# A change to a kernel

A Trainium2 kernel in raw Bass for eight cores. Each change is traced through the code before it is run; then its result is given, and at the end why.

## The reference

~~~python
import numpy as np
import jax
import jax.numpy as jnp
def _softmax(x, axis=-1):
    return jax.nn.softmax(x, axis=axis)
def _gelu(x):
    return jax.nn.gelu(x, approximate=True)
def _silu(x):
    return jax.nn.silu(x)
def _sigmoid(x):
    return jax.nn.sigmoid(x)
def _layernorm(x, axis=-1, eps=1e-5):
    m = jnp.mean(x, axis=axis, keepdims=True)
    v = jnp.var(x, axis=axis, keepdims=True)
    return (x - m) / jnp.sqrt(v + eps)
def _scatter_add(tgt, idx, src, axis=0):
    return tgt.at[idx].add(src)
def _segment_sum(src, seg, n):
    return jax.ops.segment_sum(src, seg, n)
kernel_name = 'mk_seq_preln_d1_jaxref_1024_16c090'
def setup_inputs(seed: int = 0):
    np.random.seed(seed)
    _w = jnp.asarray
    def _L0_attn_setup():
        import jax, jax.numpy as jnp
        import numpy as np
        HEADS = 16
        def fenwick_mask(T):
            m = np.zeros((T, T), dtype=bool)
            for i in range(T):
                j = i + 1
                while j <= T:
                    m[i, j - 1] = True
                    j += j & -j
                step = 1
                while i - step >= 0:
                    m[i, i - step] = True
                    step *= 2
            m &= np.tril(np.ones((T, T), dtype=bool))
            return jnp.asarray(m)
        key = jax.random.key(seed)
        ks = jax.random.split(key, 4)
        B, T, C = (2, 2048, 1024)
        x = jax.random.normal(ks[0], (B, T, C), dtype=jnp.float32)
        W_qkv = jax.random.normal(ks[1], (C, 3 * C), dtype=jnp.float32) * C ** (-0.5)
        b_qkv = jnp.zeros((3 * C,), dtype=jnp.float32)
        W_proj = jax.random.normal(ks[2], (C, C), dtype=jnp.float32) * C ** (-0.5)
        b_proj = jnp.zeros((C,), dtype=jnp.float32)
        return {'x': x, 'W_qkv': W_qkv, 'b_qkv': b_qkv, 'W_proj': W_proj, 'b_proj': b_proj}
    _L0_attn_in = _L0_attn_setup()
    def _L0_ffn_setup():
        import jax, jax.numpy as jnp
        import numpy as np
        D_MODEL = 1024
        M = 64
        INNER = 16
        key = jax.random.key(seed)
        ks = jax.random.split(key, 9)
        def init(k, shape, fan_in):
            bound = 1.0 / np.sqrt(fan_in)
            return jax.random.uniform(k, shape, jnp.float32, -bound, bound)
        x = jax.random.normal(ks[0], (16, 4096, D_MODEL), dtype=jnp.float32)
        Win = init(ks[1], (D_MODEL, M), D_MODEL)
        bin_ = init(ks[2], (M,), D_MODEL)
        W1 = init(ks[3], (M, INNER), 1)
        b1 = init(ks[4], (M, INNER), 1)
        W2 = init(ks[5], (M, INNER), INNER)
        b2 = init(ks[6], (M,), INNER)
        Wout = init(ks[7], (M, D_MODEL), M)
        bout = init(ks[8], (D_MODEL,), M)
        return {'x': x, 'Win': Win, 'bin_': bin_, 'W1': W1, 'b1': b1, 'W2': W2, 'b2': b2, 'Wout': Wout, 'bout': bout}
    _L0_ffn_in = _L0_ffn_setup()
    _d = {
        "L0_attn_x": _L0_attn_in["x"],
        "L0_attn_W_qkv": _L0_attn_in["W_qkv"],
        "L0_attn_b_qkv": _L0_attn_in["b_qkv"],
        "L0_attn_W_proj": _L0_attn_in["W_proj"],
        "L0_attn_b_proj": _L0_attn_in["b_proj"],
        "L0_ffn_Win": _L0_ffn_in["Win"],
        "L0_ffn_bin_": _L0_ffn_in["bin_"],
        "L0_ffn_W1": _L0_ffn_in["W1"],
        "L0_ffn_b1": _L0_ffn_in["b1"],
        "L0_ffn_W2": _L0_ffn_in["W2"],
        "L0_ffn_b2": _L0_ffn_in["b2"],
        "L0_ffn_Wout": _L0_ffn_in["Wout"],
        "L0_ffn_bout": _L0_ffn_in["bout"],
    }
    _x0 = _d["L0_attn_x"]
    _d["L0_attn_x"] = jax.random.normal(jax.random.fold_in(jax.random.key(seed), 1), (16, 2048, 1024), dtype=_x0.dtype)
    del _x0
    return _d
def reference(L0_attn_x, L0_attn_W_qkv, L0_attn_b_qkv, L0_attn_W_proj, L0_attn_b_proj, L0_ffn_Win, L0_ffn_bin_, L0_ffn_W1, L0_ffn_b1, L0_ffn_W2, L0_ffn_b2, L0_ffn_Wout, L0_ffn_bout):
    def _L0_attn_ref(x, W_qkv, b_qkv, W_proj, b_proj):
        import jax, jax.numpy as jnp
        import numpy as np
        HEADS = 16
        def fenwick_mask(T):
            m = np.zeros((T, T), dtype=bool)
            for i in range(T):
                j = i + 1
                while j <= T:
                    m[i, j - 1] = True
                    j += j & -j
                step = 1
                while i - step >= 0:
                    m[i, i - step] = True
                    step *= 2
            m &= np.tril(np.ones((T, T), dtype=bool))
            return jnp.asarray(m)
        B, T, C = x.shape
        H = HEADS
        Dh = C // H
        scale = Dh ** (-0.5)
        qkv = (x @ W_qkv + b_qkv).reshape(B, T, 3, H, Dh)
        qkv = jnp.transpose(qkv, (2, 0, 3, 1, 4))
        q, k, v = (qkv[0], qkv[1], qkv[2])
        attn = jnp.einsum('bhtd,bhsd->bhts', q, k) * scale
        mask = fenwick_mask(T)
        attn = jnp.where(mask[None, None], attn, -jnp.inf)
        attn = jax.nn.softmax(attn, axis=-1)
        out = jnp.einsum('bhts,bhsd->bhtd', attn, v)
        out = jnp.transpose(out, (0, 2, 1, 3)).reshape(B, T, C)
        return out @ W_proj + b_proj
    def _L0_ffn_ref(x, Win, bin_, W1, b1, W2, b2, Wout, bout):
        import jax, jax.numpy as jnp
        import numpy as np
        D_MODEL = 1024
        M = 64
        INNER = 16
        s = jnp.einsum('btd,dm->btm', x, Win) + bin_
        h = jax.nn.relu(s[..., None] * W1 + b1)
        g = jnp.einsum('btmh,mh->btm', h, W2) + b2
        out = jnp.einsum('btm,md->btd', g, Wout) + bout
        return out
    x = L0_attn_x
    x = x + _L0_attn_ref(_layernorm(x, axis=-1), L0_attn_W_qkv, L0_attn_b_qkv, L0_attn_W_proj, L0_attn_b_proj)
    x = x + _L0_ffn_ref(_layernorm(x, axis=-1), L0_ffn_Win, L0_ffn_bin_, L0_ffn_W1, L0_ffn_b1, L0_ffn_W2, L0_ffn_b2, L0_ffn_Wout, L0_ffn_bout)
    return x
~~~

## The kernel

This version passes the check below. Parts that the changes do not touch are left out, as marked.

~~~python
import contextlib
import numpy as np
import concourse.bass as bass
import concourse.mybir as mybir
from concourse.bass_utils import run_bass_kernel_spmd
F32 = mybir.dt.float32
BF16 = mybir.dt.bfloat16
AF = mybir.ActivationFunctionType
OP = mybir.AluOpType
T, CH, BPC, NCORE = 2048, 256, 2, 8
C, H = 1024, 16
TPC = CH // 128
NCH = T // CH
NDC = C // 128
NIDX = BPC * NCH
NTL = NIDX * TPC
# ... lines 17 to 33 left out
        while i - step >= 0:
            m[i, i - step] = True
            step *= 2
    m &= np.tril(np.ones((t, t), dtype=bool))
    return m
def qg_of(t):
    return t % (NCH * TPC)
def far_of(t):
    return [o for o in FAR if qg_of(t) * 128 >= o]
FARS = [sum(len(far_of(u)) for u in range(t)) for t in range(NTL + 1)]
# ... lines 44 to 51 stand in the diff
                 ("WO", z, 3), ("K", a, 0), ("PJ", b, 2), ("PJ", b, 3), ("K", a, 1), ("K", a, 2), ("K", a, 3),
                 ("V", a, 0), ("WI", b, 0), ("V", a, 1), ("V", a, 2), ("PJ", n, 0),
                 ("PJ", n, 1), ("W2", b, 0), ("V", a, 3)]
        late = [("V", NIDX - 1, 2), ("V", NIDX - 1, 3)] + [("K", 2, j) for j in range(4)]
        if n == 1:
            order = order[:14] + [("V", 2, 0), ("V", 2, 1), ("V", 2, 2), ("WI", 0, 0), ("V", 2, 3), ("PJ", 1, 0), ("PJ", 1, 1),
                                  ("W2", 0, 0)]
        jobs += [j for j in order if 0 <= j[1] < NIDX and j not in late]
    z = NIDX - 1
    jobs += [("WO", z - 2, 0), ("WO", z - 2, 1), ("V", z, 2), ("WO", z - 2, 2), ("V", z, 3), ("WO", z - 2, 3)]
    jobs += [("PJ", z - 1, 2), ("PJ", z - 1, 3), ("PJ", z, 0), ("PJ", z, 1), ("WI", z - 1, 0), ("PJ", z, 2), ("PJ", z, 3)]
    jobs += [("W2", z - 1, 0), ("WI", z, 0), ("WO", z - 1, 3), ("WI", z, 1), ("W2", z, 0), ("WO", z, 0), ("WO", z, 1)]
    jobs += [("W2", z, 1), ("WO", z, 2), ("WO", z, 3)]
    return jobs
JOBS = pool_jobs()
JOBNO = {j: k for k, j in enumerate(JOBS)}
def build_program():
# ... lines 69 to 83 left out
    def sbt(n, w, dt, p=128):
        return st.enter_context(nc.sbuf_tensor(n, [p, w], dt))
    def sem(n):
        return st.enter_context(nc.semaphore("m_" + n))
    def view(t, off, *dims):
        return bass.AP(t, off, [[t.shape[1], 128], *[list(d) for d in dims]])
    with st:
# ... lines 91 to 107 left out
        xn1 = sbt("s_xn1", TPC * C, BF16)
        xn2 = sbt("s_xn2", TPC * C, BF16)
        xT = sbt("s_xT", 2 * NDC * CH, BF16)
        xT2 = sbt("s_xT2", NDC * CH, BF16)
# ... lines 112 to 129 left out
        po = st.enter_context(nc.psum_tensor("p_o", [128, 3 * 512], F32))
        psc = [st.enter_context(nc.psum_tensor(f"p_sc{k}", [128, 512], F32)) for k in range(2)]
        pool3 = [st.enter_context(nc.psum_tensor(f"p_job{k}", [128, 512], F32)) for k in range(3)]
        BQ, BK, BV, BIN, B1, W1, W2C, B2 = 0, 8, 16, 24, 25, 33, 41, 49
        m_col, m_sm = sem("columns_in"), sem("bproj_in")
        m_id, m_eye, m_mk = sem("ident_in"), sem("eye_in"), sem("mask_in")
        m_wq, m_wk, m_wv = [[sem(f"{n}_in{p}") for p in range(4)] for n in ("wq", "wk", "wv")]
        m_wp = sem("wproj_in")
        m_wf, m_wu = sem("win_in"), sem("wout_in")
        m_dx = [[sem(f"x_in{k}{i}") for i in range(TPC)] for k in range(XR)]
        m_dy = [[sem(f"y_out{k}{i}") for i in range(TPC)] for k in range(XR)]
        m_x1t, m_x2t = [sem(f"xT_in{i}") for i in range(TPC)], [sem(f"xT2_in{i}") for i in range(TPC)]
        m_ott = sem("oT_in")
        m_x1, m_q, m_k, m_v = sem("x1"), sem("q"), sem("k"), sem("v")
        m_sc, m_pv, m_fs, m_fa = sem("scores"), sem("pv"), sem("far_scores"), sem("far_added")
# ... lines 145 to 150 stand in the diff
        m_gt, m_gtr = sem("g_tokens_copied"), sem("g_transposed")
        m_wie, m_h, m_w2e = sem("s_copied"), sem("hidden"), sem("g_copied")
        m_const, m_w2x, m_bvt, m_bpd = sem("const"), sem("w2_expanded"), sem("bv_columns"), sem("bproj_summed")
        m_bs1, m_mv1, m_n1 = sem("ln1_bn"), sem("ln1_mv"), sem("ln1_norm")
        m_bs2, m_mv2, m_n2 = sem("ln2_bn"), sem("ln2_mv"), sem("ln2_norm")
        m_ke, m_pad, m_e = sem("k_copied"), sem("q_padded"), sem("far_qk")
        m_qz = [sem(f"q_padded_in{i}") for i in range(TPC)]
        m_mask, m_rc, m_on = sem("masked"), sem("o_recip"), sem("o_norm")
        m_r1, m_r2 = sem("resid1"), sem("resid2")
        m_ltr, m_lta, m_ltd, m_hd = sem("last_tr"), sem("last_act"), sem("last_dve"), sem("hidden_dve")
        m_xb, m_fv = sem("x_bias"), sem("far_values")
# ... lines 162 to 169 left out
            return xbuf[:, o:o + 512]
        def vslot(t):
            return (t % (RING * TPC)) * VA_W
        def far_set(t, j, w0, w):
            if t < NTL - 3 or t % 2 == 0:
                return tmp[:, j * VA_W + w0:j * VA_W + w0 + w]
            if t == NTL - 3:
                return (bpb[:, :].bitcast(BF16), xn1, xT)[j][:, w0:w0 + w]
            return qT[:, w0:w0 + w] if j == 2 else ebuf[:, j * VA_W + w0:j * VA_W + w0 + w]
        def kcol(dc, t):
# ... lines 180 to 185 stand in the diff
                return m_r1, 4 * c + j + 1
            if k == "BP":
                return m_bpd, j + 1
            s, per = {"X1": (m_x1e, 2), "V": (m_ve, 4), "WI": (m_wie, 1),
                      "W2": (m_w2e, 1), "WO": (m_r2, 4)}[k]
            return s, per * c + j + 1
        def x1t(c):
            return (xT2, 0) if c == 2 else (xT, (c % 2) * NDC * CH)
        def x2t(c):
            return (xT, 0) if c == 0 else (xT2, 0)
        def first_banks(k, c):
            if k == "X1":
                return [pool3[0], pool3[1]] if c == 0 else [psc[1], po[:, 0:512]]
            if k in ("Q", "K") and c == 0:
                return [*pool3, psc[0]]
            if (k in ("Q", "K") and c == 1) or (k, c) == ("V", 0):
                return [*[po[:, b * 512:(b + 1) * 512] for b in range(3)], psc[1]][:3 if k == "V" else 4]
            return []
        def bank_of(k, c, j):
            if j < len(first_banks(k, c)):
                return first_banks(k, c)[j]
            if k == "WO" and c == NIDX - 2 and j < 3:
                return po[:, j * 512:(j + 1) * 512]
            return pool3[JOBNO[(k, c, j)] % 3]
        block = st.enter_context(nc.Block())
        @block.sync
        def _(sp):
# ... lines 213 to 220 left out
                sp.wait_ge(m_r2, 4 * c + 2 * i + 2)
                sp.dma_start(dram(d_y, c, i), x_tile(c, i)).then_inc(m_dy[c % XR][i], 16)
            for i in range(TPC):
                load_x(0, i)
            sp.dma_start(col[:, :], d_col).then_inc(m_col, 16)
            for i in range(TPC):
                load_x(1, i)
            sp.wait_ge(m_wq[3], 16)
            for i in range(TPC):
                load_x(2, i)
# ... lines 231 to 237 stand in the diff
                t, o = x1t(c)
                sp.dma_start_transpose(view(t, o + i * 128, (CH, NDC), (1, 128)),
                                       xn1[:, i * C:(i + 1) * C]).then_inc(m_x1t[i], 16)
            def x2_t(c, i):
                sp.wait_ge(m_n2, 2 * c + i + 1)
                if c > 1:
                    sp.wait_ge(m_wi, c)
                else:
                    sp.wait_ge(m_v, 4 + 8 * c)
                t, o = x2t(c)
                sp.dma_start_transpose(view(t, o + i * 128, (CH, NDC), (1, 128)),
                                       xn2[:, i * C:(i + 1) * C]).then_inc(m_x2t[i], 16)
            def o_t(t):
                sp.wait_ge(m_on, t + 1)
                if t:
                    sp.wait_ge(m_pj, 2 * t)
                sp.dma_start_transpose(view(oT, 0, (128, NDC), (1, 128)), obuf[:, 0:C]).then_inc(m_ott, 16)
            def pad_q(c, i):
                z0 = i * NDC * 256
                sp.wait_ge(m_qe, 8 * c + 8)
                sp.wait_ge(m_sc, 8 * (TPC * (c - 1) + i + 1))
                for k in range(2):
                    p = slice(64 * k, 64 * k + 64)
# ... lines 261 to 268 stand in the diff
                    x2_t(n - 1, 0)
                if prev2:
                    store_y(n - 2, 0)
                if prev:
                    o_t(TPC * n - 1)
                if prev2 and n - 2 + XR < NIDX:
                    load_x(n - 2 + XR, 0)
                if prev2:
                    store_y(n - 2, 1)
                if prev2 and n - 2 + XR < NIDX:
# ... lines 279 to 283 left out
                for i in range(TPC):
                    if n == 0:
                        load_x(3, i)
                    elif ahead:
                        x1_t(n + 2, i)
                pad_q(n + 1, 1)
            z = NIDX - 1
# ... lines 291 to 295 left out
            sp.dma_start_transpose(view(tmp, 0, (128, NDC), (1, 128)), obuf[:, 0:C]).then_inc(m_ott, 16)
# ... lines 297 to 305 left out
            for k in range(XR):
                for i in range(TPC):
                    last = 16 if (k, i) == (z % XR, 1) else 0
                    sp.wait_ge(m_dy[k][i], 16 * (NIDX // XR) + last)
        @block.gpsimd
        def _(pool):
# ... lines 312 to 325 left out
            for p in range(4):
                qkv_part(2, p, m_wv[p])
# ... lines 328 to 331 left out
                pool.wait_ge(m_n1, 2 * c + i + 1)
                for g in range(4):
                    xq = x_half(TPC * c + i, g // 2)[:, (g % 2) * 256:(g % 2) * 256 + 256]
                    pool.tensor_add(xq, xq, bpb[:, g * 256:(g + 1) * 256]).then_inc(m_xb)
            def far_values(t):
                offs = far_of(t)
                for j, o in enumerate(offs):
                    if j == 0:
                        pool.wait_ge(m_fx, FART[t + 1])
                        if t == NTL - 3:
# ... lines 342 to 348 stand in the diff
                            for i in range(TPC):
                                pool.wait_ge(m_qz[i], 32 * (NIDX - 1))
                        elif FART[t]:
                            pool.wait_ge(m_fa, FART[t])
                    v0 = vslot(t - o // 128)
                    for g in range(4):
                        w0 = g * 4 * SLOT
                        pool.tensor_mul(far_set(t, j, w0, 4 * SLOT), vaug[:, v0 + w0:v0 + w0 + 4 * SLOT],
                                        view(sct, (t % TPC) * 48 + j * 16 + 4 * g, (1, 4), (0, SLOT))).then_inc(m_fv)
                if len(offs) == 3 and t < NTL - 2:
# ... lines 359 to 366 left out
            for n in range(NIDX):
# ... lines 368 to 372 left out
                if n and n + 2 < NIDX:
                    for i in range(TPC):
                        add_bias(2 * n if n < 3 else n + 2, i)
        @block.vector
        def _(dve):
            def ln1_stats(c, i):
                dve.wait_ge(m_dx[c % XR][i], 16 * (c // XR + 1))
                for g in range(2):
                    dve.bn_stats(bs1[:, 12 * i + 6 * g:12 * i + 6 * g + 6],
                                 x_half(TPC * c + i, g)).then_inc(m_bs1)
                dve.wait_ge(m_bs1, 4 * c + 2 * i + 2)
# ... lines 384 to 393 stand in the diff
                z0 = i * NDC * 256
                dve.wait_ge(m_qe, 8)
                for k in range(2):
                    p = slice(64 * k, 64 * k + 64)
                    dst = qZ[p, z0:z0 + NDC * 256].rearrange("p (d z q) -> p d z q", d=NDC, z=2)[:, :, k, :]
                    src = qT[p, :].rearrange("p (d i q) -> p d i q", d=NDC, i=TPC)[:, :, i, :]
                    op = dve.tensor_copy(dst, src)
                op.then_inc(m_pad)
            def far_qk(t, j):
                offs = far_of(t)
# ... lines 404 to 410 left out
                dve.tensor_mul(view(ebuf, (e % 3) * C, (128, NDC), (1, 128)),
                               view(qT, (t % TPC) * 128, (CH, NDC), (1, 128)),
                               view(kT, kcol(0, u), (RING * CH, NDC), (1, 128))).then_inc(m_e)
# ... lines 414 to 418 left out
            def o_norm(t):
# ... lines 420 to 422 left out
                dve.reciprocal(view(rec, 0, (6, 3), (1, 6)), view(po, 64, (512, 3), (SLOT, 6))).then_inc(m_rc)
# ... lines 424 to 426 left out
                dve.tensor_tensor(view(obuf, 0, (384, 3), (64, 6), (1, 64)),
                                  view(po, 0, (512, 3), (SLOT, 6), (1, 64)),
                                  view(rec, 0, (6, 3), (1, 6), (0, 64)), OP.mult).then_inc(m_on)
            def resid1(t, g):
# ... lines 431 to 434 left out
                dve.tensor_tensor(x_half(t, g), bank_of("PJ", c, 2 * i + g)[:, :], x_half(t, g),
# ... lines 436 to 448 left out
            def resid2(c, j):
                dve.wait_ge(m_wo, 4 * c + j + 1)
                h = x_half(TPC * c + j // 2, j % 2)
                dve.tensor_tensor(h, bank_of("WO", c, j)[:, :], h, OP.add).then_inc(m_r2)
# ... lines 453 to 464 left out
            dve.memset(view(vaug, 64, (SLOT, RING * TPC * H), (1, 1)), 1.0)
            dve.memset(view(vaug, 65, (SLOT, RING * TPC * H), (1, 1)), 0.0).then_inc(m_const)
            for i in range(TPC):
                ln1_stats(1, i)
            for i in range(TPC):
                ln1_norm(1, i)
            dve.memset(qZ[:, :], 0.0).then_inc(m_const)
            dve.wait_ge(m_col, 16)
            dve.tensor_copy(view(hid, 0, (128, NDC), (1, 128)), view(col, BV, (1, NDC), (0, 128))).then_inc(m_bvt)
            dve.wait_ge(m_const, 4)
            pad_first(0)
            pad_first(1)
            for i in range(TPC):
# ... lines 478 to 483 stand in the diff
                prev, prev2 = n >= 1, n >= 2
                for s in range(16):
                    if s == 2 and prev:
                        o_norm(TPC * n - 1)
                    if s == 10:
                        o_norm(TPC * n)
                    if s == 4 and n == 0:
                        dve.wait_ge(m_ve, 3)
                        dve.memset(view(po, 1024 + 4 * SLOT, (1, 2 * SLOT)), 1.0).then_inc(m_const)
                    mask_p(16 * n + s)
# ... lines 494 to 502 left out
                        resid2(n - 2, 0)
                        resid2(n - 2, 1)
                    if s in (2, 3) and prev2:
                        resid2(n - 2, s)
                    if s in (4, 5, 6) and nxt:
                        far_qk(TPC * (n + 1), s - 4)
                    if s in (5, 6) and prev:
                        resid1(TPC * n - 1, s - 5)
                    if s == 8 and prev:
# ... lines 512 to 518 stand in the diff
                            dve.tensor_tensor(bpb[:, g * 512:(g + 1) * 512], bank_of("BP", 0, g)[:, :],
                                              bpb[:, g * 512:(g + 1) * 512], OP.add).then_inc(m_bpd)
                    if s == 11 and nxt:
                        far_qk(TPC * (n + 1) + 1, 0)
                    if n and s in (11, 12) and ahead:
                        ln1_norm(n + 2, s - 11)
                    if s == 12 and nxt:
                        far_qk(TPC * (n + 1) + 1, 1)
                        far_qk(TPC * (n + 1) + 1, 2)
                    if s in (13, 14):
                        resid1(TPC * n, s - 13)
            def last_copy(k, dst):
                dve.wait_ge(m_ltr, 2 * k + 2)
                dve.tensor_copy(dst, psc[1][:, :].bitcast(BF16)[:, 0:512].rearrange("p (d q) -> p d q", d=4)).then_inc(m_ltd)
# ... lines 533 to 542 left out
            z, t = NIDX - 1, NTL - 1
# ... lines 544 to 572 left out
            last_copy(0, view(tmp, VA_W + 512, (128, 4), (1, 128)))
# ... lines 574 to 580 left out
            last_copy(1, view(xT2, 4 * CH + 128, (CH, 4), (1, 128)))
# ... lines 582 to 589 left out
        def _(act):
            def ln1_rstd(c):
                act.wait_ge(m_mv1, 2 * c + 2)
                act.activation(lv1[:, :], view(mv1, 1, (2, TPC)), AF.Ln, bias=1e-5, scale=1.0).then_inc(m_lv1)
# ... lines 594 to 604 left out
            def x1_copy(c, i):
                act.wait_ge(m_x1, 2 * c + i + 1)
                act.activation(view(xT, (c % 2) * NDC * CH + i * 128, (CH, NDC), (1, 128)),
                               as_bf16(bank_of("X1", c, i)), AF.Copy).then_inc(m_x1e)
            def q_copy(c, j):
# ... lines 610 to 617 left out
                for k in range(2):
                    d = 2 * j + k
                    act.activation(qT[:, d * CH:(d + 1) * CH], bank_of("Q", c, j)[:, k * CH:(k + 1) * CH],
                                   AF.Identity, bias=col[:, BQ + d:BQ + d + 1], scale=1.0).then_inc(m_qe)
            def k_copy(c, j):
                act.wait_ge(m_k, 4 * c + j + 1)
                for k in range(2):
                    d = 2 * j + k
                    k0 = kcol(d, TPC * c)
                    act.activation(kT[:, k0:k0 + CH], bank_of("K", c, j)[:, k * CH:(k + 1) * CH], AF.Identity,
                                   bias=col[:, BK + d:BK + d + 1], scale=1.0).then_inc(m_ke)
            def v_copy(c, j):
                i, g = j // 2, j % 2
                t = TPC * c + i
                act.wait_ge(m_v, 4 * c + j + 1)
                if c and FARV[t - TPC]:
                    act.wait_ge(m_fv, 4 * FARV[t - TPC])
                if c and len(far_of(t - TPC)) == 3:
                    act.wait_ge(m_fv, 4 * FARV[t - TPC] + 4)
                act.activation(view(vaug, vslot(t) + g * 8 * SLOT, (SLOT, 8), (1, 64)),
                               bank_of("V", c, j)[:, 0:512].rearrange("p (h w) -> p h w", h=8), AF.Copy).then_inc(m_ve)
            def exp_p(s):
# ... lines 640 to 643 left out
                act.activation(pm[:, (s % 4) * 512:(s % 4) * 512 + w], psc[s % 2][:, 0:w], AF.Exp,
                               bias=-8.0, scale=0.125).then_inc(m_exp)
            def far_exp(t):
# ... lines 647 to 652 left out
                act.activation(sct[:, i * 48:i * 48 + w], po[:, 1024 + FAR0 + i * 48:1024 + FAR0 + i * 48 + w],
                               AF.Exp, bias=-8.0, scale=0.125).then_inc(m_fx)
            def s_copy(c):
                act.wait_ge(m_wi, c + 1)
                act.wait_ge(m_gtr, c)
                act.activation(sdup[:, :], bank_of("WI", c, 0)[:, 0:CH], AF.Identity, bias=col[:, BIN:BIN + 1],
                               scale=1.0).then_inc(m_wie)
            def s_tokens(c):
# ... lines 661 to 663 left out
                act.activation(view(sdup, 0, (128, TPC), (64, 2), (1, 64)),
                               view(bank_of("WI", c, 0), 0, (64, TPC), (0, 2), (1, 64)), AF.Copy).then_inc(m_st)
            def s_channels(c):
                act.wait_ge(m_str, c + 1)
                act.activation(sdup[:, :], bank_of("WI", c, 0)[:, :].bitcast(BF16)[:, 512:512 + CH], AF.Identity,
                               bias=col[:, BIN:BIN + 1], scale=1.0).then_inc(m_wie)
            def g_tokens(c):
                act.wait_ge(m_w2, c + 1)
                act.activation(sdup[:, 0:128], bank_of("W2", c, 0)[:, 0:128], AF.Copy).then_inc(m_gt)
            def g_channels(c):
# ... lines 674 to 676 left out
                act.activation(gaug[0:64, :], bank_of("W2", c, 0)[0:64, :].bitcast(BF16)[:, 512:512 + CH],
# ... lines 678 to 685 left out
            def g_copy(c):
# ... lines 687 to 689 left out
                act.activation(gaug[0:64, :], bank_of("W2", c, 0)[0:64, 0:CH], AF.Identity,
# ... lines 691 to 696 left out
            ln1_rstd(1)
            for i in range(TPC):
                x1_copy(1, i)
            act.wait_ge(m_col, 16)
            for c in range(2):
                for j in range(4):
                    q_copy(c, j)
            ln1_rstd(2)
            for c in range(2):
                for j in range(4):
# ... lines 707 to 715 stand in the diff
            k_copy(2, 3)
            for j in range(4):
                v_copy(0, j)
            for n in range(NIDX - 1):
# ... lines 720 to 727 stand in the diff
                        q_copy(n + 1, s)
                    if s == 7 and prev:
                        ln2_rstd(TPC * n - 1)
                    if s in (4, 7, 8, 9) and n > 1:
                        k_copy(n + 1, (4, 7, 8, 9).index(s))
                    if s == 10 and n > 1:
                        v_copy(n + 1, 0)
                    if s == 11 and nxt:
                        if ahead and n:
                            ln1_rstd(n + 2)
# ... lines 738 to 740 left out
                        if n > 1:
                            v_copy(n + 1, 1)
                    if s == 12:
# ... lines 744 to 747 left out
                        if n > 1 and n + 1 < NIDX - 1:
                            v_copy(n + 1, 2)
# ... lines 750 to 754 left out
                    if s == 15:
                        if prev:
                            g_tokens(n - 1)
                        if n > 1 and n + 1 < NIDX - 1:
                            v_copy(n + 1, 3)
# ... lines 760 to 762 left out
            def last_copy(k, dst):
                act.wait_ge(m_ltr, 2 * k + 1)
                act.activation(dst, psc[0][:, :].bitcast(BF16)[:, 0:512].rearrange("p (d q) -> p d q", d=4),
                               AF.Copy).then_inc(m_lta)
            def s_tile(c, i):
                act.wait_ge(m_wi, c + i + 1)
                act.activation(sdup[:, i * 128:(i + 1) * 128], bank_of("WI", c, i)[:, 0:128], AF.Identity,
# ... lines 770 to 776 left out
            def g_tile(c, i):
                act.wait_ge(m_w2, c + i + 1)
                act.activation(gaug[0:64, i * 128:(i + 1) * 128], bank_of("W2", c, i)[0:64, 0:128], AF.Identity,
                               bias=col[0:64, B2:B2 + 1], scale=1.0).then_inc(m_w2e)
            z, t = NIDX - 1, NTL - 1
            for s in range(16):
                exp_p(16 * z + s)
                if s in (3, 6):
                    v_copy(z, 2 + s // 6)
            ln2_rstd(t - 2)
            last_copy(0, view(tmp, VA_W, (128, 4), (1, 128)))
# ... lines 788 to 797 left out
            last_copy(1, view(xT2, 128, (CH, 4), (1, 128)))
# ... lines 799 to 806 left out
        def _(pe):
            taken = []
            def take(k, c, j):
                no = len(taken)
                assert JOBS[no] == (k, c, j), (JOBS[no], k, c, j)
                pe.wait_ge(*copied(JOBS[no - 3] if no >= 3 else ("K", 0, no)))
                taken.append((k, c, j))
                return pool3[no % 3]
            def transposes(b, src, o):
                for d in range(NDC):
                    t = pe.transpose(b[:, :].bitcast(BF16)[:, d * 128:(d + 1) * 128],
# ... lines 818 to 825 stand in the diff
                    if kind == "K" and p == 0:
                        pe.wait_ge(m_qe, 8 * c + 2 * j + 2)
                    for k in range(2):
                        for d in (2 * p, 2 * p + 1):
                            w = d * 3 * C + w0 + (2 * j + k) * 128
                            x0 = (c * NDC + d) * CH
                            t = pe.matmul(b[:, k * CH:(k + 1) * CH], wqkv[:, w:w + 128], xT[:, x0:x0 + CH],
                                          start=(k == 0 and d == 0), stop=(k == 1 and d == NDC - 1))
                    if p == 3:
                        t.then_inc(m_done)
            def first_v(p):
                for j in range(3):
                    i, g = j // 2, j % 2
                    b = bank_of("V", 0, j)
                    if p == 0:
                        pe.wait_ge(m_ke, 8 + 2 * j + 2)
                    for d in (2 * p, 2 * p + 1):
                        w = d * 3 * C + 2 * C + g * 512
                        t = pe.matmul(b, xT[:, d * CH + i * 128:d * CH + i * 128 + 128], wqkv[:, w:w + 512],
                                      start=(d == 0), stop=(d == NDC - 1))
                    if p == 3:
# ... lines 847 to 855 stand in the diff
                        w = d * 3 * C + w0 + (2 * j + k) * 128
                        x0 = o + d * CH
                        t = pe.matmul(b[:, k * CH:(k + 1) * CH], wqkv[:, w:w + 128], xt[:, x0:x0 + CH],
                                      start=(k == 0 and d == 0), stop=(k == 1 and d == NDC - 1))
                t.then_inc(m_done)
            def q(c, j):
                qk("Q", m_q, 0, c, j)
            def k(c, j):
                qk("K", m_k, C, c, j)
            def v(c, j):
                i, g = j // 2, j % 2
                b = take("V", c, j)
                xt, o = x1t(c)
                for d in range(NDC):
                    x0 = o + d * CH + i * 128
                    w = d * 3 * C + 2 * C + g * 512
                    t = pe.matmul(b[:, :], xt[:, x0:x0 + 128], wqkv[:, w:w + 512], start=(d == 0),
                                  stop=(d == NDC - 1))
                t.then_inc(m_v)
            def scores(s):
# ... lines 876 to 887 left out
                for d in range(nd):
                    k0 = kcol(hp, t - d)
                    m = pe.matmul(psc[s % 2][:, d * 256:(d + 1) * 256], kT[:, k0:k0 + 128], qZ[:, z0:z0 + 256],
                                  start=(d == 0), stop=(d == nd - 1))
                m.then_inc(m_sc)
            def pv(s):
                t, hp = s // 8, s % 8
                nd = min(2, qg_of(t) + 1)
                pe.wait_ge(m_mask, s + 1)
                if hp == 0:
                    pe.wait_ge(m_ve, 2 * t + 2)
                    if t:
                        pe.wait_ge(m_on, t)
                    else:
                        pe.wait_ge(m_const, 5)
                if hp == 6 and t % TPC and t + TPC < NTL and FART[t + TPC + 1]:
                    pe.wait_ge(m_fx, FART[t + TPC + 1])
                for hh in range(2):
                    h = 2 * hp + hh
                    o0 = (h // HPB) * 512 + (h % HPB) * SLOT
                    for d in range(nd):
                        p0 = (s % 4) * 512 + d * 256 + hh * 128
                        v0 = vslot(t - d) + h * SLOT
                        m = pe.matmul(po[:, o0:o0 + SLOT], pm[:, p0:p0 + 128], vaug[:, v0:v0 + SLOT],
                                      start=(h % HPB == 0 and d == 0),
                                      stop=(not far_of(t) and (h % HPB == HPB - 1 or h == H - 1)
                                            and d == nd - 1))
                m.then_inc(m_pv)
            def far_scores(t):
                offs = far_of(t)
                for j in range(len(offs)):
# ... lines 919 to 924 left out
                    for d in range(NDC):
                        o0 = 1024 + FAR0 + (t % TPC) * 48 + j * 16 + 2 * d
                        e0 = (e % 3) * C + d * 128
                        m = pe.matmul(po[:, o0:o0 + 2], ebuf[:, e0:e0 + 128], bo[:, :], start=True, stop=True)
                    m.then_inc(m_fs)
            def far_add(t):
# ... lines 931 to 934 left out
                for j in range(n):
                    for b in range(3):
                        w = min(HPB, H - b * HPB) * SLOT
                        m = pe.matmul(po[:, b * 512:b * 512 + w], ident[:, :], far_set(t, j, b * HPB * SLOT, w),
                                      start=False, stop=(j == n - 1))
                m.then_inc(m_fa)
            def proj(t, g, oT=oT):
                b = take("PJ", t // TPC, 2 * (t % TPC) + g)
# ... lines 943 to 949 left out
            def bproj(g):
                b = take("BP", 0, g)
# ... lines 952 to 956 left out
            def w_in(c):
                b = take("WI", c, 0)
                pe.wait_ge(m_x2t[0], 16 * (c + 1))
                pe.wait_ge(m_x2t[1], 16 * (c + 1))
                for d in range(NDC):
                    m = pe.matmul(b[:, 0:CH], win[:, d * 128:(d + 1) * 128], xT2[:, d * CH:(d + 1) * CH],
                                  start=(d == 0), stop=(d == NDC - 1))
                m.then_inc(m_wi)
            def w_2(c):
                b = take("W2", c, 0)
# ... lines 967 to 971 left out
            def w_in_tokens(c):
                b = take("WI", c, 0)
# ... lines 974 to 981 left out
            def s_transposes(c):
                pe.wait_ge(m_st, c + 1)
                b = bank_of("WI", c, 0)[:, :].bitcast(BF16)
# ... lines 985 to 987 left out
            def w_2_tokens(c):
                b = take("W2", c, 0)
# ... lines 990 to 997 left out
            def g_transposes(c):
                pe.wait_ge(m_gt, c + 1)
                b = bank_of("W2", c, 0)[:, :].bitcast(BF16)
# ... lines 1001 to 1003 left out
            def w_out(c, j):
                i, g = j // 2, j % 2
                b = take("WO", c, j)
# ... lines 1007 to 1011 left out
            for i in range(TPC):
                x1(0, i)
            pe.wait_ge(m_x1e, 2)
            for _ in range(WARM):
                pe.matmul(psc[1][:, :], ident[:, :], xT[:, 0:512], start=True, stop=True)
# ... lines 1017 to 1019 left out
            for i in range(TPC):
                x1(1, i)
            pe.wait_ge(m_wq[2], 16)
            first_qk("Q", m_q, 0, 0, 2)
            pe.wait_ge(m_x1e, 4)
            for p in range(3):
                first_qk("Q", m_q, 0, 1, p)
            pe.wait_ge(m_wq[3], 16)
            first_qk("Q", m_q, 0, 0, 3)
            first_qk("Q", m_q, 0, 1, 3)
            for p in range(4):
# ... lines 1031 to 1052 stand in the diff
                for s in range(0 if n else 4, 16):
                    S = 16 * n + s
                    scores(S)
                    if s == 15 and prev:
                        if n == 1:
                            pe.wait_ge(m_w2x, 1)
                            pe.wait_ge(m_wu, 16)
                        w_2_tokens(n - 1)
                    if S < 8:
                        for u in {4: (0,), 5: (1, 2), 6: (3,), 7: (4, 5)}[S]:
                            pv(u)
                    elif s not in (2, 10):
                        pv(S - 2)
# ... lines 1066 to 1068 left out
                        if prev2:
                            w_out(n - 2, 0)
                            w_out(n - 2, 1)
                    if s == 1:
                        if prev:
                            far_add(TPC * n - 1)
                        if nxt and n:
                            q(n + 1, 1)
                    if s in (2, 3):
                        if nxt and n:
# ... lines 1079 to 1086 stand in the diff
                        pv(S - 2)
                    if s in (5, 6) and prev:
                        proj(TPC * n - 1, s - 5)
                    if s == 9:
                        far_add(TPC * n)
# ... lines 1092 to 1106 stand in the diff
                            w_in_tokens(n - 1)
                        if nxt:
                            far_scores(TPC * (n + 1))
                            if n > 1:
                                v(n + 1, 1)
                    if s == 12:
                        if prev:
                            s_transposes(n - 1)
                        if n and n + 1 < NIDX - 1:
                            v(n + 1, 2 if n > 1 else 3)
# ... lines 1117 to 1120 left out
                    if s == 15:
                        if n > 1 and n + 1 < NIDX - 1:
# ... lines 1123 to 1125 left out
            def last_transposes(k, src, o):
                for h in range(2):
                    for d in range(4):
                        t = pe.transpose(psc[h][:, :].bitcast(BF16)[:, d * 128:(d + 1) * 128],
                                         src[:, o + (4 * h + d) * 128:o + (4 * h + d + 1) * 128], ident[:, :])
                    t.then_inc(m_ltr)
            def w_in_tile(c, i):
                b = take("WI", c, i)
                for d in range(NDC):
                    m = pe.matmul(b[:, 0:128], win[:, d * 128:(d + 1) * 128],
                                  xT2[:, d * CH + i * 128:d * CH + (i + 1) * 128], start=(d == 0),
# ... lines 1137 to 1142 left out
            def w_out_half(c, j):
                i, g = j // 2, j % 2
                b = take("WO", c, j)
                pe.matmul(b[:, :], gaug[:, i * 128:(i + 1) * 128], wout[:, g * 512:(g + 1) * 512], start=True,
                          stop=True).then_inc(m_wo)
            def last_proj(g):
                b = take("PJ", z, 2 + g)
# ... lines 1150 to 1158 left out
            def w_2_tile(c, i):
                b = take("W2", c, i)
# ... lines 1161 to 1167 left out
            z, t = NIDX - 1, NTL - 1
            S = 16 * z
            scores(S)
            pv(S - 2)
# ... lines 1172 to 1174 left out
            pv(S - 1)
# ... lines 1176 to 1179 left out
            pv(S)
            scores(S + 4)
            pv(S + 1)
            scores(S + 5)
            w_out(z - 2, 2)
            pv(S + 2)
            scores(S + 6)
            v(z, 3)
            pv(S + 3)
            scores(S + 7)
            w_out(z - 2, 3)
            pv(S + 4)
            scores(S + 8)
            pv(S + 5)
            scores(S + 9)
            pv(S + 6)
            pv(S + 7)
# ... lines 1197 to 1201 left out
            for s in range(8, 12):
                pv(S + s)
                scores(S + s + 4)
            proj(t - 1, 0, tmp)
            for s in range(12, 16):
                pv(S + s)
# ... lines 1208 to 1216 left out
            for j in range(3):
                pe.wait_ge(m_w2e, z)
                pe.matmul(po[:, j * 512:(j + 1) * 512], gaug[:, (j // 2) * 128:(j // 2 + 1) * 128],
# ... lines 1220 to 1278 left out
~~~

## The check

Each version is built for the chip and then run in the instruction-level simulator with its race detector on. The run must end, and the outputs must be finite and agree with the reference within bounds. A version can fail by a data race, a semaphore race, a deadlock, NaN or inf, wrong values, a read of memory that it has not written, or a refusal by the build. The simulator fills memory that was never written with NaN and refuses most reads of bytes that still belong to an earlier tile.

## Change 1, to the kernel above

~~~diff
--- before.py
+++ after.py
@@ -44,8 +44,8 @@
 FART = [sum(len(far_of(u)) > 0 for u in range(t)) for t in range(NTL + 1)]
 FARV = [sum(len(far_of(u)) + (len(far_of(u)) == 3 and u < NTL - 2) for u in range(t)) for t in range(NTL + 1)]
 def pool_jobs():
-    jobs = [("K", 2, j) for j in range(4)] + [("V", 0, 3)] + [("V", 1, j) for j in range(4)]
-    jobs += [("BP", 0, 0), ("BP", 0, 1), ("PJ", 0, 0), ("PJ", 0, 1)]
+    jobs = [("X1", 2, 0), ("X1", 2, 1)] + [("K", 2, j) for j in range(4)] + [("V", 0, 3)] + [("V", 1, j) for j in range(3)]
+    jobs += [("BP", 0, 0), ("BP", 0, 1), ("PJ", 0, 0), ("PJ", 0, 1), ("V", 1, 3)]
     for n in range(1, NIDX - 1):
         a, b, z = n + 1, n - 1, n - 2
         order = [("Q", a, 0), ("WO", z, 0), ("WO", z, 1), ("Q", a, 1), ("Q", a, 2), ("WO", z, 2), ("Q", a, 3),
@@ -145,6 +145,7 @@
         m_pj, m_bp = sem("proj"), sem("bproj_mm")
         m_wi, m_w2, m_wo = sem("win"), sem("w2"), sem("wout")
         m_lv1, m_rs1, m_lv2, m_rs2 = sem("ln1_log"), sem("ln1_rstd"), sem("ln2_log"), sem("ln2_rstd")
+        m_x1d = sem("xT_copied_dve")
         m_x1e, m_qe, m_ve = sem("xT_copied"), sem("q_copied"), sem("v_copied")
         m_exp, m_fx = sem("exp"), sem("far_exp")
         m_st, m_str = sem("s_tokens_copied"), sem("s_transposed")
@@ -180,6 +181,8 @@
             return dc * RING * CH + (t % (RING * TPC)) * 128
         def copied(job):
             k, c, j = job
+            if (k, c) == ("X1", 2):
+                return m_x1d, j + 1
             if k in ("Q", "K"):
                 return (m_qe if k == "Q" else m_ke), 8 * c + 2 * j + 2
             if k == "PJ":
@@ -231,7 +234,7 @@
             sp.dma_start(bpb[:, :], d_bproj.unsqueeze(0).broadcast_to([128, C])).then_inc(m_sm, 16)
             def x1_t(c, i):
                 sp.wait_ge(m_n1, 2 * c + i + 1)
-                if i == 0 and c > 2:
+                if i == 0:
                     sp.wait_ge(m_v, 4 * (c - 1))
                     if c == 4:
                         sp.wait_ge(m_wi, 1)
@@ -261,8 +264,6 @@
                     dst = qZ[p, z0:z0 + NDC * 256].rearrange("p (d z q) -> p d z q", d=NDC, z=2)[:, :, k, :]
                     src = qT[p, :].rearrange("p (d i q) -> p d i q", d=NDC, i=TPC)[:, :, i, :]
                     sp.dma_start(dst, src).then_inc(m_qz[i], 16)
-            for i in range(TPC):
-                x1_t(2, i)
             for n in range(NIDX - 1):
                 ahead, prev, prev2 = n + 2 < NIDX, n >= 1, n >= 2
                 if prev:
@@ -342,7 +343,7 @@
                             pool.wait_ge(m_xb, 4 * NTL)
                             pool.wait_ge(m_v, 4 * (NIDX - 1))
                             for i in range(TPC):
-                                pool.wait_ge(m_x1t[i], 16 * (NIDX - 2))
+                                pool.wait_ge(m_x1t[i], 16 * (NIDX - 3))
                         elif t == NTL - 2:
                             pool.wait_ge(m_fa, FART[t - 1])
                         elif t == NTL - 1:
@@ -384,10 +385,10 @@
                 dve.bn_aggr(mv1[:, 2 * i:2 * i + 2], bs1[:, 12 * i:12 * i + 12]).then_inc(m_mv1)
             def ln1_norm(c, i):
                 dve.wait_ge(m_rs1, c + 1)
-                if c in (1, 2):
+                if c in (1, 2, 3):
                     dve.wait_ge(m_x1, 2 * (c - 1) + i + 1)
-                if c > 2:
-                    dve.wait_ge(m_x1t[i], 16 * (c - 2))
+                if c > 3:
+                    dve.wait_ge(m_x1t[i], 16 * (c - 3))
                 dve.tensor_scalar(xn1[:, i * C:(i + 1) * C], x_tile(c, i), mv1[:, 2 * i:2 * i + 1],
                                   rs1[:, i:i + 1], OP.subtract, OP.mult).then_inc(m_n1)
             def pad_first(i):
@@ -478,6 +479,10 @@
                 ln1_stats(2, i)
             for i in range(TPC):
                 ln1_norm(2, i)
+            for i in range(TPC):
+                dve.wait_ge(m_x1, 4 + i + 1)
+                dve.tensor_copy(view(xT2, i * 128, (CH, NDC), (1, 128)),
+                                bank_of("X1", 2, i)[:, :].bitcast(BF16).rearrange("p (d q) -> p d q", d=NDC)).then_inc(m_x1d)
             dve.wait_ge(m_mk, 16)
             for n in range(NIDX - 1):
                 nxt, ahead = n + 1 < NIDX, n + 2 < NIDX
@@ -512,7 +517,7 @@
                         ln2_norm(TPC * n - 1)
                     if n and s in (7, 10) and ahead:
                         ln1_stats(n + 2, (7, 10).index(s))
-                    if s == 10 and n == 0:
+                    if s == 11 and n == 0:
                         dve.wait_ge(m_sm, 16)
                         for g in range(2):
                             dve.wait_ge(m_bp, g + 1)
@@ -707,9 +712,9 @@
                     k_copy(c, j)
             act.wait_ge(m_const, 3)
             k_copy(2, 0)
-            k_copy(2, 1)
             exp_p(0)
             exp_p(1)
+            k_copy(2, 1)
             k_copy(2, 2)
             exp_p(2)
             exp_p(3)
@@ -720,8 +725,8 @@
                 nxt, ahead, prev = n + 1 < NIDX, n + 2 < NIDX, n >= 1
                 for s in range(0 if n else 4, 16):
                     exp_p(16 * n + s)
-                    if n == 0 and s in (4, 5, 6, 7):
-                        v_copy(1, s - 4)
+                    if n == 0 and s in (4, 6, 8, 15):
+                        v_copy(1, (4, 6, 8, 15).index(s))
                     if n == 1 and s in (7, 8, 9, 12):
                         v_copy(2, (7, 8, 9, 12).index(s))
                     if s in (0, 1, 2, 3) and nxt and n:
@@ -818,8 +823,9 @@
                                      src[:, o + d * 128:o + (d + 1) * 128], ident[:, :])
                 return t
             def x1(c, i):
+                b = take("X1", c, i) if c == 2 else bank_of("X1", c, i)
                 pe.wait_ge(m_n1, 2 * c + i + 1)
-                transposes(bank_of("X1", c, i), xn1, i * C).then_inc(m_x1)
+                transposes(b, xn1, i * C).then_inc(m_x1)
             def first_qk(kind, m_done, w0, c, p):
                 for j in range(4):
                     b = bank_of(kind, c, j)
@@ -847,9 +853,11 @@
                         t.then_inc(m_v)
             def qk(kind, m_done, w0, c, j):
                 b = take(kind, c, j)
-                if j == 0:
-                    pe.wait_ge(m_x1t[0], 16 * (c - 1))
-                    pe.wait_ge(m_x1t[1], 16 * (c - 1))
+                if j == 0 and c == 2:
+                    pe.wait_ge(m_x1d, 2)
+                elif j == 0:
+                    pe.wait_ge(m_x1t[0], 16 * (c - 2))
+                    pe.wait_ge(m_x1t[1], 16 * (c - 2))
                 xt, o = x1t(c)
                 for k in range(2):
                     for d in range(NDC):
@@ -1031,22 +1039,25 @@
                 pe.wait_ge(m_wk[p], 16)
                 first_qk("K", m_k, C, 0, p)
                 first_qk("K", m_k, C, 1, p)
+            for i in range(TPC):
+                x1(2, i)
             pe.wait_ge(m_const, 3)
-            k(2, 0)
-            k(2, 1)
             pe.wait_ge(m_wv[0], 16)
             first_v(0)
+            k(2, 0)
             scores(0)
             scores(1)
-            k(2, 2)
+            k(2, 1)
             pe.wait_ge(m_wv[1], 16)
             first_v(1)
+            k(2, 2)
             scores(2)
             scores(3)
+            pe.wait_ge(m_wv[2], 16)
+            first_v(2)
             k(2, 3)
-            for p in (2, 3):
-                pe.wait_ge(m_wv[p], 16)
-                first_v(p)
+            pe.wait_ge(m_wv[3], 16)
+            first_v(3)
             v(0, 3)
             for n in range(NIDX - 1):
                 nxt, prev, prev2 = n + 1 < NIDX, n >= 1, n >= 2
@@ -1079,8 +1090,8 @@
                             q(n + 1, s)
                         if prev2:
                             w_out(n - 2, s)
-                    if n == 0 and s in (4, 5, 6, 7):
-                        v(1, s - 4)
+                    if n == 0 and s in (4, 6, 8, 15):
+                        v(1, (4, 6, 8, 15).index(s))
                     if n == 1 and s in (7, 8, 9):
                         v(2, s - 7)
                     if s == 2:
@@ -1092,15 +1103,15 @@
                     if s in (4, 7, 8, 9) and n > 1:
                         k(n + 1, (4, 7, 8, 9).index(s))
                     if s == 10:
+                        if n > 1:
+                            v(n + 1, 0)
+                        pv(S - 2)
+                    if s == 11:
                         if n == 0:
                             pe.wait_ge(m_wp, 16)
                             pe.wait_ge(m_bvt, 1)
                             bproj(0)
                             bproj(1)
-                        if n > 1:
-                            v(n + 1, 0)
-                        pv(S - 2)
-                    if s == 11:
                         if prev:
                             if n == 1:
                                 pe.wait_ge(m_wf, 16)
~~~

### Trace

1. Hunks in order.
- `pool_jobs`: `("X1", 2, 0/1)` go to the head; `("V", 1, 3)` moves behind `("PJ", 0, 1)`. Touches the `pool3` rotation.
- New semaphore `m_x1d`.
- `copied`: X1 of chunk 2 maps to `m_x1d, j + 1`.
- `x1_t`: the `m_v` wait now holds for every c with i == 0.
- SP: `x1_t(2, i)` removed, so `m_x1t` counts one chunk less.
- Pool: `m_x1t` target becomes `16 * (NIDX - 3)`.
- `ln1_norm`: c = 3 waits on `m_x1`; c > 3 on `16 * (c - 3)`.
- DVE: two `tensor_copy` from bank X1(2, i) into `xT2`.
- DVE: BP sums move from s == 10 to s == 11.
- ACT: `k_copy(2, 1)` after `exp_p(1)`; `v_copy(1, ·)` at s = 4, 6, 8, 15.
- PE: `x1` takes for c == 2; `qk` waits; the prologue order; V(1) at 4, 6, 8, 15; BP at s == 11.

2. Job order against `take`. The list begins X1(2,0), X1(2,1), K(2,0..3), V(0,3), V(1,0..2), BP0, BP1, PJ(0,0), PJ(0,1), V(1,3). PE: `x1(2, 0)`, `x1(2, 1)`, `k(2, 0..3)`, `v(0, 3)`, then V(1,0) at s=4, V(1,1) at 6, V(1,2) at 8, BP at 11, PJ(0,·) presumably at 13 and 14 (left out; DVE has `resid1(TPC * n, s - 13)`), V(1,3) at 15. The assert agrees. The list had 13 jobs and now has 15, so later jobs rotate by two banks; `bank_of` follows `JOBNO`, so both sides move together. For z = 7, `WO` of chunk 6 with j < 3 is exempt from JOBNO in `bank_of`, and is written to `po` by separate matmuls, while its job (6,3) stays in the list. Unchanged.

3. Is `bank_of("X1", 2, i)` the bank that was taken? `first_banks("X1", 2)` returns `[psc[1], po[:, 0:512]]` for any c other than 0. `bank_of` tests `j < len(first_banks(k, c))`, so for c = 2, j = 0 it gives `psc[1]`, and j = 1 gives `po[:, 0:512]`. `take` in `x1` returns `pool3[0]` and `pool3[1]`. The diff does not alter `first_banks` in any printed hunk; the line `return [pool3[0], pool3[1]] if c == 0 else [psc[1], po[:, 0:512]]` is printed context outside the hunks. So PE transposes go to `pool3[0]`, `pool3[1]`, while DVE copies from `psc[1]` and `po` bank 0.

4. Does anything rescue that? `psc[1]` at that time: X1(1,0), then `first_banks` for Q and K of chunk 1 gives `[po0, po1, po2, psc[1]]`, so `psc[1]` last held K(1,3) and `po` bank 0 held K(1,0); V(0,0) then goes to `po` bank 0. DVE waits only `dve.wait_ge(m_x1, 4 + i + 1)`, values 5 and 6, raised by transposes that landed in other banks. No line writes transposed chunk 2 into `psc[1]` or `po` bank 0. The rearrange shape fits (1024 bf16, d = 8, q = 128), so the copy builds; its contents are fp32 K values read as bf16 halves. The suspicion stands: wrong banks are read.

5. What orders the misdirected read of `po[:, 0:512]`? DVE reads it after `m_x1` reaches 6. On PE, after `x1(2, 1)` come `pe.wait_ge(m_const, 3)`, `pe.wait_ge(m_wv[0], 16)` and `first_v(0)`. Its j = 0 writes `bank_of("V", 0, 0)`, which is `po[:, 0:512]`, after `pe.wait_ge(m_ke, 8 + 2 * j + 2)`, that is 10: ACT has copied K(1,0). `m_ke` is raised by ACT alone, `m_wv[0]` by a load DMA, and `m_const` 3 by DVE work that stands in program order before these copies. The wait on `m_x1d` sits in `qk` for `k(2, 0)`, issued after `first_v(0)`. So PE's write of `po` bank 0 and DVE's read of the same bytes have no order between them. The PSUM page says a TensorE write and a VectorE read on one bank and quadrant together raise a collision. This is a race.

6. The read of `psc[1]`. ACT's `k_copy(1, 3)` reads `psc[1]` after `m_k` reaches 8. DVE's copy for i = 0 waits on `m_x1` only; ACT and DVE are independent, so both may read one bank at once. The PSUM page counts two engines reading one bank as a collision too. PE's overwrite by `scores(1)` comes after `k(2, 0)` has waited `m_x1d` 2, so that write is ordered.

7. Is a value fault present as well? `xT2` feeds `k(2, j)`, later `q(2, ·)` and `v(2, ·)`, through `x1t(2) = (xT2, 0)`. Reading the low halves of fp32 numbers as bf16 gives arbitrary exponents, about one in 256 all ones, which is NaN or inf. So even with a lucky schedule K of chunk 2 is garbage. The race precedes it: `po` bank 0 is touched before `k(2, 0)` multiplies anything.

8. Does `take` protect the written banks? X1(2,0) waits `copied(("K", 0, 0))`, `m_ke` 2, and X1(2,1) waits 4: ACT has left `pool3[0]` and `pool3[1]`. K(2,1), job 3, waits `copied(X1(2,0))`, `m_x1d` 1. Sound on that side.

9. Transpose count. `x1_t` now starts at c = 3, one chunk earlier in `m_x1t`: `qk` c = 3 waits 16, Pool `16 * 5` for chunks 3 to 7, `ln1_norm` c = 4 waits 16. These agree. For c = 3, `ln1_norm` waits `m_x1` 5 and 6, where the transposes have read `xn1`; sound. `x1_t(3, 0)` still waits `m_v` 8, as before.

10. ACT order. PE issues `k(2, 0)`, scores 0 and 1, then `k(2, 1)`; ACT copies K(2,0), exp 0, exp 1, K(2,1). K(2,3), job 5, needs K(2,0) copied. No cycle appears. At s = 11, BP0 (job 10) waits V(1,0), copied at s = 4. PJ(0,0) waits V(1,2), copied at s = 8. V(1,3), job 14, waits BP1's `m_bpd`, raised by DVE at s = 11. V(1,3) at s = 15 precedes chunk 1's `pv`, which needs `m_ve` for its second tile. No deadlock shows.

11. Weighing. The certain fault is the bank mismatch: `first_banks` sends X1 of chunk 2 to `psc[1]` and `po` while PE writes `pool3`. Its first visible form should be the unordered pair on `po` bank 0, `first_v(0)` against DVE's copy (with ACT against DVE on `psc[1]` beside it). Without a race report, NaN or wrong values would follow from garbage in `xT2`. The forecast is a data race, with NaN second.

Verdict before the run: it fails with a data race (chance of passing: 3 in 100).

### Result

The version produced NaN or inf.

~~~text
NonfiniteError: p_sc1 has 250 nan elements, 0.19073486328125%
~~~

## Trying a fix

Steps 3, 4 and 7 found this fault. p_sc1 is `psc[1]`, and 250 NaN elements at 0.19073486328125% mean 131072 elements, the bank read as 128 by 1024 bf16 by the first DVE copy. `first_banks` must leave X1 of chunk 2 to `JOBNO`.

~~~diff
--- before.py
+++ after.py
@@ -198,5 +198,5 @@
             return (xT, 0) if c == 0 else (xT2, 0)
         def first_banks(k, c):
-            if k == "X1":
+            if k == "X1" and c < 2:
                 return [pool3[0], pool3[1]] if c == 0 else [psc[1], po[:, 0:512]]
             if k in ("Q", "K") and c == 0:
~~~

For chunk 2 `first_banks` now falls through to an empty list, so `bank_of` gives `pool3[0]` and `pool3[1]`, the banks that `take` returned. `m_x1` orders the copies after the transposes, and `m_x1d` holds K(2,1), K(2,2) and the reads of `xT2`. The DVE reads of `psc[1]` and `po`, with their races, disappear. The remaining risk is a second fault in the new prologue order or the later V and BP positions, where waits are left out; the printed counts agree. Chance of passing: 88 in 100.

The patched version passed the check.

The run confirms that with X1 of chunk 2 in the `JOBNO` banks the version passes; the patched version was not run on a chip. The patch cures the fault: it adds no wait and keeps every hunk of the change. Another place to mend would be the DVE copy's `bank_of("X1", 2, i)`, given `pool3[i]` instead, since `take` hands X1(2, i) that bank. No hunk was tested alone.

## Why change 1 failed

The deciding rule comes from the code: the bank that PE's `take` hands out and the bank that the reader's `bank_of` names must be one bank. In the passing kernel X1 covered only chunks 0 and 1, both sides took their banks from `first_banks`, and its `else` branch meant chunk 1 alone. On a chip (not run) `xT2` would hold garbage, and chunk 2's K, Q and V would be wrong.

The trace in hindsight. Steps 3, 4 and 7 found the mismatch and the NaN; the ranking in steps 7 and 11 failed. "The race precedes it: `po` bank 0 is touched before `k(2, 0)` multiplies anything" assumed that NaN is met only at the matmul. The copy loop runs i = 0 first, so `psc[1]` is read as bf16 before `po` bank 0, and the NaN sit in that operand already. The overlap of step 6 is two reads, and the run stopped without reporting it; the PSUM page counts it as a collision. The `po` pair of step 5 is unordered in the printed lines, though the run stopped without reporting it; the patched version has neither overlap.

Numbers to correct: NIDX is 2 × 8 = 16, so in step 2 z is 15 and the exempt WO chunk is 14, and in step 9 Pool waits for `16 * 13`, chunks 3 to 15. Step 9's "one chunk earlier" should say that the DMA transposes start one chunk later, with every count one chunk lower.

To carry over. When a job moves to rotating banks through `take`, evaluate the reader's `bank_of` for the new index, its fixed-bank branch included. Where the wrong bank is read under another dtype, test that first read for NaN before ranking a race that comes later on the same engine.
